# Unrolling the attention phase's chunk and step loops in Python, and feeding the gathers' row indices straight from the resident index tiles in attention and messages

A Trainium2 kernel in raw Bass, reviewed for correctness before it was run.

## The reference

~~~python
import numpy as np
import jax
import jax.numpy as jnp
def _softmax(x, axis=-1):
    return jax.nn.softmax(x, axis=axis)
def _gelu(x):
    return jax.nn.gelu(x, approximate=True)
def _silu(x):
    return jax.nn.silu(x)
def _sigmoid(x):
    return jax.nn.sigmoid(x)
def _layernorm(x, axis=-1, eps=1e-05):
    m = jnp.mean(x, axis=axis, keepdims=True)
    v = jnp.var(x, axis=axis, keepdims=True)
    return (x - m) / jnp.sqrt(v + eps)
def _scatter_add(tgt, idx, src, axis=0):
    return tgt.at[idx].add(src)
def _segment_sum(src, seg, n):
    return jax.ops.segment_sum(src, seg, n)
kernel_name = 'mk_gnn_preln_d2_gnn_r8_45853c'
def setup_inputs(seed: int=0):
    np.random.seed(seed)
    _w = jnp.asarray
    def _rec_inputs():
        import jax
        import jax.numpy as jnp
        _gk = jax.random.key(seed)
        x = -0.0005121 + 1.001 * jax.random.normal(jax.random.fold_in(_gk, 1), (6250, 64), jnp.float32)
        src = jax.random.randint(jax.random.fold_in(_gk, 2), (200000,), 0, 6250, jnp.int32)
        dst = jnp.minimum((6250 * jax.random.uniform(jax.random.fold_in(_gk, 3), (200000,)) ** 2.0).astype(jnp.int32), 49999)
        _o = jnp.argsort(dst, stable=True)
        src = src[_o]
        dst = dst[_o]
        edge_attr_64 = -8.16379e-05 + 0.999858 * jax.random.normal(jax.random.fold_in(_gk, 12), (200000, 64), jnp.float32)
        return (x, src, dst, edge_attr_64)
    x, src, dst, edge_attr_64 = _rec_inputs()
    def _L0_gnn_setup():
        import jax, jax.numpy as jnp
        import numpy as np
        N = 6250
        E = 100000
        DIN = 64
        DEMB = 64
        H = 4
        DH = DEMB // H
        DFFN = DIN
        SLOPE = 0.2
        key = jax.random.key(seed)
        ks = jax.random.split(key, 9)
        s = 0.05
        return {'node_attr': jax.random.normal(ks[0], (N, DIN), jnp.float32), 'edge_index': jax.random.randint(ks[1], (E, 2), 0, N, dtype=jnp.int32), 'Wl': jax.random.normal(ks[2], (DEMB, DIN), jnp.float32) * s, 'Wr': jax.random.normal(ks[3], (DEMB, DIN), jnp.float32) * s, 'att': jax.random.normal(ks[4], (1, H, DH), jnp.float32) * s, 'W1': jax.random.normal(ks[5], (DFFN, DEMB + DIN), jnp.float32) * s, 'b1': jnp.zeros((DFFN,), jnp.float32), 'W2': jax.random.normal(ks[6], (DEMB, DFFN), jnp.float32) * s, 'b2': jnp.zeros((DEMB,), jnp.float32)}
    _L0_gnn_all = _L0_gnn_setup()
    _L0_gnn_in = {k: v for k, v in _L0_gnn_all.items() if k in ('Wl', 'Wr', 'att', 'W1', 'b1', 'W2', 'b2')}
    del _L0_gnn_all
    def _L1_gnn_setup():
        import jax, jax.numpy as jnp
        import numpy as np
        N_NODES = 12500
        N_EDGES = 200000
        EMB = 64
        BN_EPS = 1e-05
        key = jax.random.key(seed)
        ks = jax.random.split(key, 8)
        node_feats = jax.random.normal(ks[0], (N_NODES, EMB), dtype=jnp.float32)
        edge_feats = jax.random.normal(ks[1], (N_EDGES, EMB), dtype=jnp.float32)
        src = jax.random.randint(ks[2], (N_EDGES,), 0, N_NODES, dtype=jnp.int32)
        dst = jax.random.randint(ks[3], (N_EDGES,), 0, N_NODES, dtype=jnp.int32)
        lim1 = 1.0 / np.sqrt(EMB)
        lim2 = 1.0 / np.sqrt(2 * EMB)
        W1 = jax.random.uniform(ks[4], (EMB, 2 * EMB), minval=-lim1, maxval=lim1, dtype=jnp.float32)
        b1 = jax.random.uniform(ks[5], (2 * EMB,), minval=-lim1, maxval=lim1, dtype=jnp.float32)
        W2 = jax.random.uniform(ks[6], (2 * EMB, EMB), minval=-lim2, maxval=lim2, dtype=jnp.float32)
        b2 = jax.random.uniform(ks[7], (EMB,), minval=-lim2, maxval=lim2, dtype=jnp.float32)
        bn_gamma = jnp.ones((EMB,), dtype=jnp.float32)
        bn_beta = jnp.zeros((EMB,), dtype=jnp.float32)
        return {'node_feats': node_feats, 'edge_feats': edge_feats, 'src': src, 'dst': dst, 'W1': W1, 'b1': b1, 'W2': W2, 'b2': b2, 'bn_gamma': bn_gamma, 'bn_beta': bn_beta}
    _L1_gnn_all = _L1_gnn_setup()
    _L1_gnn_in = {k: v for k, v in _L1_gnn_all.items() if k in ('W1', 'b1', 'W2', 'b2', 'bn_gamma', 'bn_beta')}
    del _L1_gnn_all
    return {'x': x, 'src': src, 'dst': dst, 'edge_attr_64': edge_attr_64, 'L0_gnn_Wl': _L0_gnn_in['Wl'], 'L0_gnn_Wr': _L0_gnn_in['Wr'], 'L0_gnn_att': _L0_gnn_in['att'], 'L0_gnn_W1': _L0_gnn_in['W1'], 'L0_gnn_b1': _L0_gnn_in['b1'], 'L0_gnn_W2': _L0_gnn_in['W2'], 'L0_gnn_b2': _L0_gnn_in['b2'], 'L1_gnn_W1': _L1_gnn_in['W1'], 'L1_gnn_b1': _L1_gnn_in['b1'], 'L1_gnn_W2': _L1_gnn_in['W2'], 'L1_gnn_b2': _L1_gnn_in['b2'], 'L1_gnn_bn_gamma': _L1_gnn_in['bn_gamma'], 'L1_gnn_bn_beta': _L1_gnn_in['bn_beta']}
def reference(x, src, dst, edge_attr_64, L0_gnn_Wl, L0_gnn_Wr, L0_gnn_att, L0_gnn_W1, L0_gnn_b1, L0_gnn_W2, L0_gnn_b2, L1_gnn_W1, L1_gnn_b1, L1_gnn_W2, L1_gnn_b2, L1_gnn_bn_gamma, L1_gnn_bn_beta):
    import jax
    import jax.numpy as jnp
    def _L0_gnn_ref(node_attr, edge_index, Wl, Wr, att, W1, b1, W2, b2):
        import jax, jax.numpy as jnp
        import numpy as np
        N = 6250
        E = 100000
        DIN = 64
        DEMB = 64
        H = 4
        DH = DEMB // H
        DFFN = DIN
        SLOPE = 0.2
        ngl = (node_attr @ Wl.T).reshape(N, H, DH)
        ngr = (node_attr @ Wr.T).reshape(N, H, DH)
        idx = jnp.concatenate([edge_index, edge_index[:, ::-1]], axis=0)
        src, dst = (idx[:, 0], idx[:, 1])
        gl = ngl[src]
        gr = ngr[dst]
        score = (att * jax.nn.leaky_relu(gl + gr, SLOPE)).sum(-1)
        m = jax.ops.segment_max(score, src, num_segments=N)
        ex = jnp.exp(score - m[src])
        denom = jax.ops.segment_sum(ex, src, num_segments=N)
        alpha = ex / (denom[src] + 1e-16)
        out = jax.ops.segment_sum(gr * alpha[:, :, None], src, num_segments=N)
        out = out.reshape(N, H * DH)
        h = jnp.concatenate([out, node_attr], axis=1)
        h = jax.nn.gelu(h @ W1.T + b1, approximate=False)
        return h @ W2.T + b2
    def _L1_gnn_ref(node_feats, edge_feats, src, dst, W1, b1, W2, b2, bn_gamma, bn_beta):
        import jax, jax.numpy as jnp
        import numpy as np
        N_NODES = 12500
        N_EDGES = 200000
        EMB = 64
        BN_EPS = 1e-05
        n_nodes = node_feats.shape[0]
        msg = node_feats[src] + edge_feats
        agg = jax.ops.segment_sum(msg, dst, num_segments=n_nodes)
        h = jax.nn.relu(agg @ W1 + b1) @ W2 + b2
        mean = jnp.mean(h, axis=0)
        var = jnp.mean(jnp.square(h - mean), axis=0)
        h = (h - mean) * jax.lax.rsqrt(var + BN_EPS) * bn_gamma + bn_beta
        return h
    edge_index_t = jnp.stack([src, dst], axis=1)
    h = jnp.maximum(_layernorm(x, axis=-1), 0.0)
    x = x + _L0_gnn_ref(h, edge_index_t, L0_gnn_Wl, L0_gnn_Wr, L0_gnn_att, L0_gnn_W1, L0_gnn_b1, L0_gnn_W2, L0_gnn_b2)
    h = jnp.maximum(_layernorm(x, axis=-1), 0.0)
    x = x + _L1_gnn_ref(h, edge_attr_64, src, dst, L1_gnn_W1, L1_gnn_b1, L1_gnn_W2, L1_gnn_b2, L1_gnn_bn_gamma, L1_gnn_bn_beta)
    return x
_drawn_inputs = setup_inputs
def setup_inputs(seed=0):
    import zlib
    import numpy as np
    out = dict(_drawn_inputs(seed))
    spreads = {'L0_gnn_b1': (0.0, 0.1),
     'L0_gnn_b2': (0.0, 0.1),
     'L1_gnn_bn_gamma': (1.0, 0.2),
     'L1_gnn_bn_beta': (0.0, 0.1)}
    factors = {'L0_gnn_Wl': 64.0,
     'L0_gnn_Wr': 2.783,
     'L0_gnn_att': 34.984,
     'L1_gnn_b1': 8.0,
     'L1_gnn_b2': 64.0}
    for name, (base, spread) in spreads.items():
        noise = np.random.default_rng([zlib.crc32(name.encode()), seed]).standard_normal(out[name].shape)
        drawn = base * np.exp(spread * noise) if base else spread * noise
        out[name] = jnp.asarray(drawn.astype(out[name].dtype))
    for name, factor in factors.items():
        out[name] = (out[name] * factor).astype(out[name].dtype)
    return out
~~~

## The kernel before

This version passed the check below.

Parts that the change does not touch are left out, as marked.

~~~python
from contextlib import ExitStack
import numpy as np
import concourse.bass as bass
from concourse import mybir
F32 = mybir.dt.float32
BF16 = mybir.dt.bfloat16
I32 = mybir.dt.int32
ALU = mybir.AluOpType
ACT = mybir.ActivationFunctionType
AX = mybir.AxisListType
P = 128
N, E, D = 6250, 200000, 64
HEADS = 4
DH = D // HEADS
SLOPE = 0.2
LN_EPS = 1e-5
BN_EPS = 1e-5
BLOCKS = -(-N // P)
LAST = N - (BLOCKS - 1) * P
EDGE_TILES = 16
EDGE_GROUP = EDGE_TILES * P
EDGE_GROUPS = -(-E // EDGE_GROUP)
FULL_EDGES = (EDGE_GROUPS - 1) * EDGE_GROUP
TAIL_PARTS = (E - FULL_EDGES) // EDGE_TILES
EDGE_COLS = EDGE_GROUPS * EDGE_TILES
FULL_COLS = EDGE_COLS - EDGE_TILES
GROUP_TILES = 4
GROUP = GROUP_TILES * P
LOG_P, LOG_ROW = 7, 12
ROW = 1 << LOG_ROW
SORT_LOG = LOG_P + LOG_ROW
NODE_BITS = 13
NODE_MASK = (1 << NODE_BITS) - 1
KEY_BIT = 1 << (2 * NODE_BITS + 1)
NO_KEY = float(np.array([KEY_BIT | ((1 << 2 * NODE_BITS) - 1)], np.int32).view(np.float32)[0])
CHUNKS = 13
CHUNK_ROWS = 32
GROUPS = 832
assert GROUPS * GROUP >= 2 * E + BLOCKS * (GROUP - 1) and GROUPS * GROUP <= 1 << SORT_LOG
TILES = GROUPS * GROUP_TILES
CHUNK_GROUPS = GROUPS // CHUNKS
CHUNK_TILES = TILES // CHUNKS
ROW_TILES = CHUNK_TILES // CHUNK_ROWS
SCAN = ROW_TILES * P
STEP_GROUPS = 2
STEP_TILES = STEP_GROUPS * GROUP_TILES
STEP = STEP_TILES * P
STEPS = GROUPS // STEP_GROUPS
CHUNK_STEPS = STEPS // CHUNKS
GATHER_SLOTS = 8
LAG = 4
PAD = GATHER_SLOTS * STEP_TILES
SORTED_STEPS = (1 << SORT_LOG) // STEP
FAR = 8192.0
BIG = 1e30
ACCW = DH + 1
SHIFT = 16384
def at_least(eng, sem, value):
    if isinstance(value, int) and value <= 0:
        return
    eng.wait_ge(sem, value)
def load_blocks(eng, tile, dram, sem):
    full = (BLOCKS - 1) * P
    eng.dma_start(tile[:, 0:BLOCKS - 1, :], dram[0:full, :].rearrange("(b p) f -> p b f", p=P)).then_inc(sem, 16)
    eng.dma_start(tile[0:LAST, BLOCKS - 1, :], dram[full:N, :]).then_inc(sem, 16)
def store_blocks(eng, dram, tile, sem):
    full = (BLOCKS - 1) * P
    eng.dma_start(dram[0:full, :].rearrange("(b p) f -> p b f", p=P), tile[:, 0:BLOCKS - 1, :]).then_inc(sem, 16)
    eng.dma_start(dram[full:N, :], tile[0:LAST, BLOCKS - 1, :]).then_inc(sem, 16)
class Chain:
    def __init__(self, eng, sem):
        self.eng, self.sem, self.n, self.turns = eng, sem, 0, 0
    def link(self, ins):
        self.n += 1
        ins.then_inc(self.sem, 1)
        self.eng.wait_ge(self.sem, self.turns + self.n)
class Memory:
    pass
def layernorm_steps(m, chain, dve, x, h, square, s_var, s_std, turn):
    chain.link(nc_reduce(dve, m.mean[:, :], x[:, :, :]))
    chain.link(dve.tensor_scalar(m.mean[:, :], m.mean[:, :], 1.0 / D, None, ALU.mult))
    spread = m.mean[:, :].unsqueeze(2).to_broadcast([P, BLOCKS, D])
    chain.link(dve.tensor_tensor(h[:, :, :], x[:, :, :], spread, ALU.subtract))
    chain.link(dve.tensor_tensor(square[:, :, :], h[:, :, :], h[:, :, :], ALU.mult))
    chain.link(nc_reduce(dve, m.var[:, :], square[:, :, :]))
    dve.tensor_scalar(m.var[:, :], m.var[:, :], 1.0 / D, LN_EPS, ALU.mult, ALU.add).then_inc(s_var, 1)
    dve.wait_ge(s_std, turn)
    chain.link(dve.reciprocal(m.rstd[:, :], m.rstd[:, :]))
    chain.link(dve.tensor_tensor(m.mean[:, :], m.rstd[:, :], m.rstd[:, :], ALU.mult))
# ... lines 90 to 96 left out
def build(nc, t, out, stop=None):
    with ExitStack() as whole:
        m = Memory()
        m.nc, m.t, m.out = nc, t, out
        def sb(name, shape, dt, ctx=whole):
            return ctx.enter_context(nc.sbuf_tensor(name, shape, dt))
        def sem(name):
            return whole.enter_context(nc.semaphore(name))
        m.sb, m.sem = sb, sem
        m.s_pool = sem("s_pool")
        m.bank = [whole.enter_context(nc.psum_tensor(f"bank{i}", [P, 512], F32)) for i in range(8)]
        m.gr_table = nc.dram_tensor("gr_table", (N, D), F32).ap()
        m.h2_table = nc.dram_tensor("h2_table", (N, D), F32).ap()
        m.gl_table = nc.dram_tensor("gl_table", (BLOCKS, P, D), F32).ap()
        m.gr_rows = nc.dram_tensor("gr_rows", (STEPS, P, STEP_TILES * D), F32).ap()
        m.place_rows = nc.dram_tensor("place_rows", (SORTED_STEPS, STEP), BF16).ap()
        m.pen_rows = nc.dram_tensor("pen_rows", (SORTED_STEPS, SCAN), BF16).ap()
# ... lines 114 to 176 left out
def prepare(m, ctx):
# ... lines 178 to 226 left out
    VECTOR_COUNTS = 28
    with nc.Block() as block:
# ... lines 229 to 243 left out
        def _(act):
# ... lines 245 to 255 left out
            ):
                act.dma_start(tile, dram).then_inc(s_weights, 16)
            act.wait_ge(s_var0, 1)
            nc.scalar.activation(m.rstd[:, :], m.var[:, :], ACT.Sqrt).then_inc(s_std0, 1)
# ... lines 260 to 274 left out
        def _(pool):
            pool.memset(m.ident[:, :], 0.0).then_inc(s_ident, 1)
            pool.iota(m.iota_row[:, :], [[1, P]], base=0, channel_multiplier=0,
                      allow_small_or_imprecise_dtypes=True).then_inc(s_const, 1)
            pool.iota(m.iota_node[:, :], [[P, BLOCKS]], base=0, channel_multiplier=1,
                      allow_small_or_imprecise_dtypes=True).then_inc(s_const, 1)
            pool.iota(iota_group[:, :], [[1, GROUPS]], base=0, channel_multiplier=0,
                      allow_small_or_imprecise_dtypes=True).then_inc(s_const, 1)
            pool.iota(ordinal[:, :], [[P, GROUP_TILES]], base=0, channel_multiplier=1,
                      allow_small_or_imprecise_dtypes=True).then_inc(s_const, 1)
            pool.iota(pad_key[:, :], [[1, BLOCKS]], base=0, channel_multiplier=0).then_inc(s_const, 1)
            pool.wait_ge(s_ident, 1)
# ... lines 287 to 291 left out
            pool.partition_all_reduce(spans[:, :, :].rearrange("p a g -> p (a g)"),
                                      span[:, :, :].rearrange("p a g -> p (a g)"), P,
                                      bass.bass_isa.ReduceOp.max).then_inc(s_spans, 1)
        @block.tensor
        def _(pe):
# ... lines 297 to 317 left out
            pe.wait_ge(s_cnt, 1)
            pe.matmul(bank[5][:, 0:BLOCKS], m.ones[:, :], below[:, :], start=True, stop=True).then_inc(s_cnt_ps, 1)
            pe.wait_ge(s_end, 1)
            pe.transpose(bank[6][0:BLOCKS, 0:P], ends[:, :], m.ident[:, :]).then_inc(s_end_ps, 1)
# ... lines 322 to 328 left out
        def _(dve):
# ... lines 330 to 359 left out
            c.link(nc_reduce(dve, span[:, 1, :], src_f[:, EDGE_COLS:].rearrange("p (g t) -> p g t", t=EDGE_TILES), ALU.min))
            dve.tensor_scalar(span[:, 1, :], span[:, 1, :], -1.0, None, ALU.mult).then_inc(s_span, 1)
            for b in range(VECTOR_COUNTS):
                c.link(dve.tensor_scalar(junk, src_f[:, :], float(P * (b + 1)), None, ALU.is_lt, ALU.add,
# ... lines 364 to 408 left out
            c.link(dve.tensor_copy(end_col[:, :], bank[6][0:BLOCKS, 0:1]))
            dve.tensor_scalar(past[:, :], iota_group[:, :], end_col[:, 0:1], None, ALU.is_ge).then_inc(s_past, 1)
            dve.wait_ge(s_past_ps, 1)
            half = GROUPS // 2
# ... lines 413 to 417 left out
def sort(m, ctx):
# ... lines 419 to 428 left out
    HALF = ROW // 2
# ... lines 430 to 524 left out
def decode(m, ctx, final):
# ... lines 526 to 542 left out
    rows = TILES // squares
    def tile_view(tile, k):
        return tile[:, 0:TILES].rearrange("p (r j) -> p j r", j=squares)[:, 4 * k:4 * k + 4, :]
    with nc.Block() as block:
        @block.sync
        def _(sp):
            sp.wait_ge(s_seg, 1)
            sp.dma_start(before[1:P, :], seg[0:P - 1, ROW - 1:ROW]).then_inc(s_before, 16)
            sp.wait_ge(s_place_r, 1)
            sp.dma_start(m.place_rows[:, :].rearrange("(p s) c -> p (s c)", p=P), place_r[:, :]).then_inc(s_rows, 16)
# ... lines 553 to 569 left out
        def _(dve):
# ... lines 571 to 583 left out
            c.link(dve.tensor_tensor(pad_f[:, 0:1], seg[:, 0:1], before[:, :], ALU.not_equal))
            dve.tensor_scalar(pen_r[:, :], pad_f[:, :], -BIG, None, ALU.mult).then_inc(s_pen_r, 1)
            dve.wait_ge(s_moved, 8)
            dve.wait_ge(s_pen_r, 1)
# ... lines 588 to 596 left out
def attention(m, ctx):
    nc, sb, sem, bank = m.nc, m.sb, m.sem, m.bank
    U = GATHER_SLOTS
    V = 4
    outer = CHUNK_STEPS // U
    SW = STEP_TILES * D
    PAIRS = STEP_TILES * HEADS
    rows = [sb(f"rows{k}", [P, STEP_TILES, D], F32, ctx) for k in range(U)]
    rows2 = [sb(f"rows_again{k}", [P, STEP_TILES, D], F32, ctx) for k in range(V)]
    stage = [sb(f"stage{k}", [P, STEP_TILES], I32, ctx) for k in range(U)]
    place_b = [sb(f"place_b{k}", [P, STEP], BF16, ctx) for k in range(V)]
    hot_t = [sb(f"hot_t{k}", [P, STEP], F32, ctx) for k in range(LAG)]
    gl_s = [sb(f"gl_step{k}", [P, STEP_GROUPS, D], F32, ctx) for k in range(U)]
    hot2 = [sb(f"hot_sum{k}", [P, STEP_TILES, P], BF16, ctx) for k in range(LAG)]
    fore = sb("fore", [P, SCAN], F32, ctx)
    z, leaky = (fore[:, i * SW:(i + 1) * SW].rearrange("p (g f) -> p g f", f=D) for i in range(2))
    wide = sb("wide", [P, SW + STEP_TILES * HEADS * ACCW], F32, ctx)
    top = wide[:, 0:SCAN]
    weighed = wide[:, 0:SW].rearrange("p (g f) -> p g f", f=D)
# ... lines 616 to 630 left out
    same = sb("same", [1, HEADS], F32, ctx)
    newer = sb("newer", [1, HEADS], F32, ctx)
    again = sb("again", [1, HEADS + 1], F32, ctx)
    again_all = sb("again_all", [P, HEADS + 1], F32, ctx)
    is_node = sb("is_node", [P, 1], F32, ctx)
    factor = sb("factor", [P, HEADS], F32, ctx)
    s_staged = sem("s_staged")
    s_pool = m.s_pool
    s_sp = sem("s_sp")
    s_gath = [sem(f"s_gath{k}") for k in range(U)]
    s_store = [sem(f"s_store{k}") for k in range(U)]
    s_load = [sem(f"s_load{k}") for k in range(V)]
    s_place = [sem(f"s_place{k}") for k in range(V)]
# ... lines 644 to 657 left out
    s_edge, s_edge_ps = sem("s_edge"), sem("s_edge_ps")
    s_inits, s_inits_ps = sem("s_inits"), sem("s_inits_ps")
    s_again_arg, s_again = sem("s_again_arg"), sem("s_again")
    s_arg, s_exp = sem("s_arg"), sem("s_exp")
    s_back_ps = sem("s_back_ps")
    s_weights_act, s_weights_dve = sem("s_weights_act"), sem("s_weights_dve")
    SCAN_LINKS = 24
    HALF = ROW_TILES // 2
    class Part:
        def __init__(self, c):
            known = isinstance(c, int)
            self.c = c
            self.score = not known or c < CHUNKS
            self.sum = not known or c >= 1
    def loop(eng, part, body):
        body(part, part.c * outer, True)
        with eng.Fori(part.c * outer + 1, part.c * outer + outer) as j:
            body(part, j, False)
    def walk(eng, turn):
        for c in range(2):
            turn(Part(c))
        with eng.Fori(2, CHUNKS) as c:
            turn(Part(c))
        turn(Part(CHUNKS))
    def sums_of(slot, i):
        return bank[4 + slot][:, i * 3 * HEADS * ACCW:(i + 1) * 3 * HEADS * ACCW]
    terms_by_tile = terms[:, :, :].rearrange("p (g h) w -> p g (h w)", h=HEADS)
    def place_loads(j, k):
        return (j * (U // V) + k // V + 1) * 16
    with nc.Block() as block:
        @block.gpsimd
        def _(pool):
            def body(j):
                for k in range(U):
                    q = U * j + k
                    at_least(pool, s_store[k], j * 16)
                    at_least(pool, s_z, q - U + 1)
                    pool.wait_ge(s_staged, q + 1)
                    pool.sem_inc(s_pool, 1)
                    for g in range(STEP_TILES):
                        pool.indirect_dma_start(rows[k][:, g, :], None, m.gr_table[:, :],
                                                bass.IndirectOffsetOnAxis(stage[k][:, g:g + 1], 0)).then_inc(s_gath[k], 16)
            body(0)
            with pool.Fori(1, CHUNKS * outer) as j:
                body(j)
        @block.sync
        def _(sp):
            def load_place(q, slot):
                at_least(sp, s_hot, q - V + 1)
                sp.dma_start(place_b[slot][:, :], m.place_rows[bass.ds(q, 1), :].to_broadcast([P, STEP])
                             ).then_inc(s_place[slot], 16)
            def load_left(q, slot):
                for i in range(STEP_GROUPS):
                    blk = sp.value_load(m.blk_i[0:1, bass.ds(q * STEP_GROUPS + i, 1)], min_val=0, max_val=BLOCKS - 1)
                    sp.dma_start(gl_s[slot][:, i, :], m.gl_table[bass.ds(blk, 1), :, :].rearrange("b p f -> p (b f)")
                                 ).then_inc(s_gl[slot], 16)
            def body(part, j, first):
                for k in range(U):
                    q, r = U * j + k, U * j + k - CHUNK_STEPS
# ... lines 717 to 721 left out
                    if part.score:
                        load_place(q + LAG + 2, (k + LAG + 2) % V)
                        load_left(q + LAG + 2, (k + LAG + 2) % U)
                        sp.wait_ge(s_gath[k], (j + 1) * 16 * STEP_TILES)
                        sp.dma_start(m.gr_rows[bass.ds(q, 1), :, :].rearrange("q p f -> p (q f)"),
                                     rows[k][:, :, :].rearrange("p g f -> p (g f)")).then_inc(s_store[k], 16)
            for q in range(LAG + 2):
                load_place(q, q % V)
                load_left(q, q)
            def turn(part):
                loop(sp, part, body)
                if part.score:
                    for k in range(U):
                        sp.wait_ge(s_store[k], (part.c * outer + outer) * 16)
                    sp.sem_inc(s_sp, 1)
            walk(sp, turn)
            for q in range(STEPS + LAG + 2 - V, STEPS + LAG + 2):
                sp.wait_ge(s_place[q % V], (q // V + 1) * 16)
                sp.wait_ge(s_gl[q % U], (q // U + 1) * 16 * STEP_GROUPS)
        @block.tensor
        def _(pe):
            def left(slot, loads):
                pe.wait_ge(s_gl[slot], loads * 16 * STEP_GROUPS)
                for g in range(STEP_TILES):
                    last = pe.matmul(bank[slot % LAG][:, g * D:(g + 1) * D], hot_t[slot % LAG][:, g * P:(g + 1) * P],
                                     gl_s[slot][:, g // GROUP_TILES, :], start=True, stop=True)
                return last
            def scatter(slot):
# ... lines 750 to 753 left out
                return last
            def body(part, j, first):
                for k in range(U):
                    q = U * j + k
# ... lines 758 to 766 left out
            def scan(part):
# ... lines 768 to 790 left out
                for g in range(ROW_TILES):
                    last = pe.transpose(bank[6 + g // HALF][:, g % HALF * P:(g % HALF + 1) * P],
                                        score_s[:, g * P:(g + 1) * P], m.ident[:, :])
                last.then_inc(s_back_ps, 1)
            for q in range(LAG):
                pe.wait_ge(s_hot, q + 1)
                left(q, 1).then_inc(s_step, 1)
            def turn(part):
                loop(pe, part, body)
                if part.score:
                    scan(part)
            walk(pe, turn)
        def half_of_weights(i):
            return (weights[:, :, :].rearrange("p (r g) h -> p g h r", g=ROW_TILES)[:, i * HALF:(i + 1) * HALF],
                    bank[6 + i][:, :].rearrange("p (g h r) -> p g h r", g=HALF, h=HEADS))
        @block.scalar
        def _(act):
            def load_pens(c):
                for h in range(HEADS):
                    act.dma_start(pen_s[h * CHUNK_ROWS:(h + 1) * CHUNK_ROWS, 0:SCAN],
                                  m.pen_rows[bass.ds(c * CHUNK_ROWS, CHUNK_ROWS), :]).then_inc(s_pens, 16)
            load_pens(0)
            def body(part, j, first):
                if not part.sum:
                    return
# ... lines 816 to 818 left out
                    nc.scalar.copy(parts[k % LAG][:, :, 0, :], terms_by_tile).then_inc(s_hi, 1)
                    act.wait_ge(s_rest, r + 1)
                    nc.scalar.copy(parts[k % LAG][:, :, 1, :], rest[:, :, :]).then_inc(s_mid, 1)
            def turn(part):
                c = part.c
                if part.sum:
                    loop(act, part, body)
                if not part.score:
                    return
                act.wait_ge(s_score, (c + 1) * CHUNK_STEPS)
                nc.scalar.copy(top[:, :].rearrange("p (g h r) -> p g h r", g=ROW_TILES, h=HEADS),
                               scores[:, :, :].rearrange("p (r g) h -> p g h r", g=ROW_TILES)
                               ).then_inc(s_sorted, 1)
                act.wait_ge(s_scores_ps, c + 1)
                nc.scalar.copy(score_s[:, 0:HALF * P], bank[6][:, :]).then_inc(s_score_s, 1)
                if part.sum:
                    act.wait_ge(s_again_arg, c)
                    nc.scalar.activation(again[:, 0:HEADS], again[:, 0:HEADS], ACT.Exp).then_inc(s_again, 1)
                act.wait_ge(s_arg, c + 1)
                nc.scalar.activation(score_s[:, :], score_s[:, :], ACT.Exp).then_inc(s_exp, 1)
                if not isinstance(c, int) or c + 1 < CHUNKS:
                    load_pens(c + 1)
                act.wait_ge(s_back_ps, c + 1)
                out, in_ = half_of_weights(0)
                nc.scalar.copy(out, in_).then_inc(s_weights_act, 1)
            walk(act, turn)
            act.wait_ge(s_pens, (CHUNKS + 1) * 16 * HEADS)
        @block.vector
        def _(dve):
            chain = Chain(dve, s_chain)
            att = m.att[:, :].unsqueeze(1).to_broadcast([P, STEP_TILES, D])
            places = m.iota_row[:, :].unsqueeze(1).to_broadcast([P, STEP_TILES, P])
            def hot_of(q, slot, place_slot, loads):
                dve.wait_ge(s_place[place_slot], loads)
                dve.tensor_scalar(hot_t[slot][:, :], place_b[place_slot][:, :], m.iota_node[:, 0:1], None, ALU.is_equal
                                  ).then_inc(s_hot, 1)
            def stage_of(k, q):
                return dve.tensor_scalar(stage[k][:, :], m.row_of[:, bass.ds(q * STEP_TILES, STEP_TILES)], 0.0, None,
                                         ALU.add)
            def accumulate(r, slot, i):
                blk = dve.value_load(m.blk_i[0:1, bass.ds(r * STEP_GROUPS + i, 1)], min_val=0, max_val=BLOCKS - 1)
                sums = m.acc[:, bass.ds(blk, 1), :, :].rearrange("p b w f -> p (b w f)")
                at_least(dve, s_acc, STEP_GROUPS * r + i)
                dve.tensor_tensor(sums, sums, sums_of(slot, i), ALU.add).then_inc(s_acc, 1)
            def body(part, j, first):
                for k in range(U):
                    q, r = U * j + k, U * j + k - CHUNK_STEPS
                    add = part.sum and not (first and k < LAG)
                    tile = q * STEP_TILES - part.c * CHUNK_TILES
                    if not isinstance(tile, int):
                        tile = nc.s_assert_within(tile, 0, CHUNK_TILES - STEP_TILES, skip_runtime_bounds_check_because=
                                                  "a chunk's steps are its tiles")
                    dve.wait_ge(s_step, q + 1)
                    if part.score:
                        dve.wait_ge(s_gath[k], (j + 1) * 16 * STEP_TILES)
                        dve.tensor_tensor(z[:, :, :], bank[k % LAG][:, 0:SW].rearrange("p (g f) -> p g f", f=D),
                                          rows[k][:, :, :], ALU.add).then_inc(s_z, 1)
                    if part.sum:
                        weight = weights[:, bass.ds(tile, STEP_TILES), :].rearrange("p g h -> p (g h)")
                        dve.wait_ge(s_load[k % V], place_loads(j - outer, k))
                        dve.tensor_tensor(terms[:, :, 0:DH],
                                          rows2[k % V][:, :, :].rearrange("p g (h f) -> p (g h) f", f=DH),
# ... lines 881 to 891 left out
                    if part.sum:
                        dve.wait_ge(s_hi, r + 1)
                        dve.tensor_tensor(rest[:, :, :], terms_by_tile, parts[k % LAG][:, :, 0, :], ALU.subtract
                                          ).then_inc(s_rest, 1)
                        at = m.place[:, bass.ds(r * STEP_TILES, STEP_TILES)].unsqueeze(2).to_broadcast([P, STEP_TILES, P])
                        dve.tensor_tensor(hot2[k % LAG][:, :, :], places, at, ALU.is_equal)
                    if part.score:
                        dve.wait_ge(s_leaky, q + 1)
                        dve.tensor_tensor(weighed[:, :, :], leaky[:, :, :], att, ALU.mult).then_inc(s_weighed, 1)
                        at_least(dve, s_gath[(k - 1) % U], (j + (k > 0)) * 16 * STEP_TILES)
                        stage_of((k - 1) % U, q + U - 1).then_inc(s_staged, 1)
                    if part.sum:
                        dve.wait_ge(s_mid, r + 1)
                        dve.tensor_tensor(parts[k % LAG][:, :, 2, :], rest[:, :, :], parts[k % LAG][:, :, 1, :], ALU.subtract
                                          ).then_inc(s_parts, 1)
                    if part.score:
                        dve.wait_ge(s_weighed, q + 1)
                        dve.sem_inc(s_dve_wait, 1)
                        nc_reduce(dve, scores[:, bass.ds(tile, STEP_TILES), :].rearrange("p g h -> p (g h)"),
                                  weighed[:, :, :].rearrange("p g (h f) -> p (g h) f", f=DH)).then_inc(s_score, 1)
            def scan(part):
                c = part.c
                down = slice(None, None, -1)
                dve.wait_ge(s_pens, (c + 1) * 16 * HEADS)
                dve.tensor_copy(edge_cols[:, 0:1], pen_s[:, 0:1])
                nc_reduce(dve, edge_cols[:, 1:2], pen_s[:, 1:SCAN], ALU.min)
                dve.wait_ge(s_scores_ps, c + 1)
                dve.tensor_copy(score_s[:, HALF * P:], bank[7][:, :]).then_inc(s_score_s, 1)
                dve.wait_ge(s_score_s, 2 * (c + 1))
                chain.link(dve.tensor_tensor_scan(fore[:, :], pen_s[:, 0:SCAN], score_s[:, :], -BIG, ALU.add, ALU.max))
# ... lines 922 to 948 left out
                before = inits[:, 1, :].rearrange("p (h r) -> p h r", h=HEADS)[:, :, 0:CHUNK_ROWS - 1]
                dve.tensor_tensor(before, before, back[:, :, 1:], ALU.add).then_inc(s_inits, 1)
                chain.link(dve.tensor_copy(latest[:, :, 0], ahead[:, :, CHUNK_ROWS]))
                dve.wait_ge(s_inits_ps, c + 1)
# ... lines 953 to 969 left out
                        [P, 3, HEADS, ACCW]), ALU.mult))
                dve.wait_ge(s_back_ps, c + 1)
                out, in_ = half_of_weights(1)
                dve.tensor_copy(out, in_).then_inc(s_weights_dve, 1)
                dve.wait_ge(s_weights_dve, c + 1)
                dve.wait_ge(s_weights_act, c + 1)
            for k in range(U - 1):
                stage_of(k, k).then_inc(s_staged, 1)
            chain.link(dve.memset(m.acc[:, :, :, :], 0.0))
            dve.memset(pen_s[:, SCAN:SCAN + 1], 0.0)
            dve.memset(least[:, :, :], -BIG)
            dve.memset(latest[:, :, :], -BIG)
            dve.memset(link[:, :, :], -BIG)
            chain.link(dve.memset(inits[:, :, :], -BIG))
            for q in range(LAG):
                hot_of(q, q, q % V, (q // V + 1) * 16)
            def turn(part):
                c = part.c
                loop(dve, part, body)
                if part.sum:
                    for i in range(LAG):
                        dve.wait_ge(s_step, c * CHUNK_STEPS + CHUNK_STEPS + i + 1)
                        for g in range(STEP_GROUPS):
                            accumulate((c - 1) * CHUNK_STEPS + CHUNK_STEPS - LAG + i, i, g)
                    dve.wait_ge(s_acc, c * CHUNK_GROUPS)
                if part.score:
                    before = chain.n
                    if not isinstance(c, int):
                        chain.turns = (c - 2) * SCAN_LINKS
                    scan(part)
                    if part.sum:
                        assert chain.n - before == SCAN_LINKS, chain.n - before
            walk(dve, turn)
def attention_nodes(m, ctx):
    nc, sb, sem, bank = m.nc, m.sb, m.sem, m.bank
    share = sb("share", [P, BLOCKS * HEADS], F32, ctx)
    mixed = sb("mixed", [P, BLOCKS, D], F32, ctx)
    mixed_t = [sb(f"mixed_t{i}", [D, 512], F32, ctx) for i in range(2)]
    normed_t = [sb(f"normed_t{i}", [D, 512], F32, ctx) for i in range(2)]
# ... lines 1009 to 1020 left out
    with nc.Block() as block:
        @block.gpsimd
        def _(pool):
            pool.iota(m.nodes[:, :], [[1, BLOCKS * P]], base=0, channel_multiplier=0,
                      allow_small_or_imprecise_dtypes=True).then_inc(s_layer1, 1)
            pool.memset(m.agg[:, :, :, :], 0.0).then_inc(s_layer1, 1)
            pool.tensor_copy(m.dst_f[:, :], m.dst[:, :]).then_inc(s_layer1, 1)
# ... lines 1028 to 1036 left out
        def _(pe):
# ... lines 1038 to 1045 left out
            def hidden(r):
# ... lines 1047 to 1051 left out
                pe.matmul(hid, m.w1t_out[:, :], mixed_t[r % 2][:, 0:n * P], start=True, stop=False)
                pe.matmul(hid, m.w1t_h[:, :], normed_t[r % 2][:, 0:n * P], start=False, stop=True).then_inc(s_hid_ps, 1)
            def output(r):
                n = rounds[r][1]
# ... lines 1056 to 1116 left out
def messages(m, ctx):
    nc, sb, sem, bank = m.nc, m.sb, m.sem, m.bank
    attrs = m.t["edge_attr_64"]
    U, V = 6, 3
    HALF = EDGE_TILES // 2
    HALVES = 2 * EDGE_GROUPS
    SW = HALF * D
    rows = [sb(f"message{k}", [P, HALF, D], F32, ctx) for k in range(U)]
    edge = [sb(f"edge{k}", [P, 2, HALF, D], F32, ctx) for k in range(V)]
    stage = [sb(f"edge_stage{k}", [P, HALF], I32, ctx) for k in range(U)]
    hot = [sb(f"edge_hot{k}", [P, HALF, P], BF16, ctx) for k in range(4)]
    hot_more = sb("edge_hot_more", [P, 2, HALF, P], BF16, ctx)
    parts = [sb(f"edge_parts{k}", [P, HALF, 3, D], BF16, ctx) for k in range(4)]
    s_staged, s_pool = sem("s_edge_staged"), m.s_pool
    s_gath = [sem(f"s_edge_gath{k}") for k in range(U)]
    s_edge = [sem(f"s_edge{k}") for k in range(V)]
    s_message = sem("s_message")
    s_hi, s_rest, s_mid, s_parts = sem("s_edge_hi"), sem("s_edge_rest"), sem("s_edge_mid"), sem("s_edge_parts")
    s_first_ps = sem("s_edge_first_ps")
    s_hot = sem("s_edge_hot")
    s_sum_ps = sem("s_edge_sum_ps")
    s_agg = sem("s_agg")
    s_rel = sem("s_dst_rel")
    def steps_before(eng, g):
        return eng.value_load(m.step_of[0:1, g:g + 1], min_val=0, max_val=BLOCKS * EDGE_GROUPS)
    def message_of(h):
        return bank[4 + h % 2][:, 0:SW].rearrange("p (t f) -> p t f", f=D)
    with nc.Block() as block:
        @block.gpsimd
        def _(pool):
            for h in range(HALVES):
                k = h % U
                at_least(pool, s_message, h - U + 1)
                pool.wait_ge(s_staged, h + 1)
                pool.sem_inc(s_pool, 1)
                for e in range(HALF):
                    pool.indirect_dma_start(rows[k][:, e, :], None, m.h2_table[:, :],
                                            bass.IndirectOffsetOnAxis(stage[k][:, e:e + 1], 0)).then_inc(s_gath[k], 16)
        @block.sync
        def _(sp):
            full = attrs[0:FULL_EDGES, :].rearrange("(g p t) f -> g p (t f)", p=P, t=EDGE_TILES)
            tail = attrs[FULL_EDGES:E, :].rearrange("(p t) f -> p (t f)", t=EDGE_TILES)
            for g in range(EDGE_GROUPS):
                k = g % V
                at_least(sp, s_message, 2 * (g - V + 1))
                if g == EDGE_GROUPS - 1:
                    sp.dma_start(edge[k][0:TAIL_PARTS, :, :, :].rearrange("p a t f -> p (a t f)"), tail).then_inc(s_edge[k], 16)
# ... lines 1164 to 1167 left out
        def _(pe):
# ... lines 1169 to 1174 left out
            for g in range(EDGE_GROUPS):
# ... lines 1176 to 1178 left out
                pe.wait_ge(s_parts, 2 * g + 2)
                scatter(bank[g % 2], hot[(2 * g + 1) % 4], 2 * g + 1, False, True).then_inc(s_first_ps, 1)
                with pe.If_lt(pe.to_reg(before), pe.to_reg(end)), pe.Fori(before, end) as r:
                    pe.wait_ge(s_hot, r + 1)
                    scatter(bank[2], hot_more[:, 0, :, :], 2 * g, True, False)
                    scatter(bank[2], hot_more[:, 1, :, :], 2 * g + 1, False, True).then_inc(s_sum_ps, 1)
                before = end
        @block.scalar
        def _(act):
            for h in range(HALVES):
                act.wait_ge(s_message, h + 1)
                nc.scalar.copy(parts[h % 4][:, :, 0, :], message_of(h)).then_inc(s_hi, 1)
                act.wait_ge(s_rest, h + 1)
                nc.scalar.copy(parts[h % 4][:, :, 1, :], message_of(h)).then_inc(s_mid, 1)
        @block.vector
        def _(dve):
            def stage_of(k, h):
                return dve.tensor_scalar(stage[k][:, :], m.src[:, h * HALF:(h + 1) * HALF], 0.0, None, ALU.add)
            def hot_of(out, numbers, to, n):
                return dve.tensor_tensor(out, numbers.unsqueeze(1).to_broadcast([P, n, P]),
                                         to.unsqueeze(2).to_broadcast([P, n, P]), ALU.is_equal)
            def add_first(g, steps):
                blk = dve.value_load(m.first_of[0:1, g:g + 1], min_val=0, max_val=BLOCKS - 1)
                sums = m.agg[:, bass.ds(blk, 1), :, :].rearrange("p b w f -> p (b w f)")
                dve.wait_ge(s_agg, steps + g + 1)
                dve.wait_ge(s_first_ps, g + 1)
                dve.tensor_tensor(sums, sums, bank[g % 2][:, 0:3 * D], ALU.add).then_inc(s_agg, 1)
            for k in range(U - 1):
                stage_of(k, k).then_inc(s_staged, 1)
            dve.tensor_copy(bank[3][:, 0:P], m.iota_row[:, :]).then_inc(s_rel, 1)
            to_first = m.dst_f[:, :].rearrange("p (g t) -> p g t", t=EDGE_TILES)
            dve.tensor_tensor(to_first, to_first,
                              m.first_all[:, :].unsqueeze(2).to_broadcast([P, EDGE_GROUPS, EDGE_TILES]),
                              ALU.subtract).then_inc(s_rel, 1)
            dve.wait_ge(s_rel, 2)
            dve.sem_inc(s_agg, 1)
            before = steps_before(dve, 0)
            for g in range(EDGE_GROUPS):
                for way in range(2):
                    h = 2 * g + way
                    k = h % U
                    message, piece = message_of(h), parts[h % 4]
                    if h + U - 1 < HALVES:
                        at_least(dve, s_gath[(h - 1) % U], ((h - 1) // U + 1) * 16 * HALF)
                        stage_of((h - 1) % U, h + U - 1).then_inc(s_staged, 1)
                    dve.wait_ge(s_edge[g % V], (g // V + 1) * 16)
                    dve.wait_ge(s_gath[k], (h // U + 1) * 16 * HALF)
                    dve.tensor_tensor(message, rows[k][:, :, :], edge[g % V][:, way, :, :], ALU.add).then_inc(s_message, 1)
                    hot_of(hot[h % 4][:, :, :], bank[3][:, 0:P], m.dst_f[:, h * HALF:(h + 1) * HALF], HALF)
                    dve.wait_ge(s_hi, h + 1)
                    dve.tensor_tensor(message, message, piece[:, :, 0, :], ALU.subtract).then_inc(s_rest, 1)
                    if g and not way:
                        add_first(g - 1, before)
                    dve.wait_ge(s_mid, h + 1)
# ... lines 1233 to 1250 left out
def message_nodes(m, ctx):
# ... lines 1252 to 1270 left out
    with nc.Block() as block:
        @block.tensor
        def _(pe):
# ... lines 1274 to 1287 left out
            def output(r):
# ... lines 1289 to 1292 left out
                pe.matmul(bank[4 + r % 2][0:D, 0:n * P], m.w2_l1[:, :], hidden_t[r % 2][:, 0:n * P], start=True,
                          stop=True).then_inc(s_y_ps, 1)
            pe.wait_ge(s_whole, 1)
            for r in range(len(rounds) + 2):
# ... lines 1297 to 1368 left out
        def _(sp):
            sp.wait_ge(s_add, len(turns))
            store_blocks(sp, m.out, m.x, s_out)
            sp.wait_ge(s_out, 32)
_INS = ['x', 'src', 'dst', 'edge_attr_64', 'L0_gnn_Wl', 'L0_gnn_Wr', 'L0_gnn_att', 'L0_gnn_W1', 'L0_gnn_b1',
        'L0_gnn_W2', 'L0_gnn_b2', 'L1_gnn_W1', 'L1_gnn_b1', 'L1_gnn_W2', 'L1_gnn_b2', 'L1_gnn_bn_gamma',
        'L1_gnn_bn_beta']
def kernel(**inputs):
# ... lines 1377 to 1380 left out
    for name in _INS:
        a = np.ascontiguousarray(inputs[name])
        arrays[f"in_{name}"] = a
        t[name] = nc.dram_tensor(f"in_{name}", a.shape, mybir.dt.from_np(a.dtype), kind="ExternalInput").ap()
    out = nc.dram_tensor("out_0", (N, D), F32, kind="ExternalOutput").ap()
# ... lines 1386 to 1389 left out
~~~

## The change

The attention phase replaces its per-engine hardware loops with Python loops, so that every step index, semaphore target and slice computed from the loop counters is a constant. With constant columns, the indirect gathers can take their offsets directly from `m.row_of` and `m.src`. The small `stage` tiles, the Vector copies that filled them and the `s_staged` handshake are removed in both phases. The chain's turn offset, the fixed scan link count and the surplus penalty load all existed for the runtime loops, and they go too.

~~~diff
--- before.py
+++ after.py
@@ -68,13 +68,13 @@
     eng.dma_start(dram[0:full, :].rearrange("(b p) f -> p b f", p=P), tile[:, 0:BLOCKS - 1, :]).then_inc(sem, 16)
     eng.dma_start(dram[full:N, :], tile[0:LAST, BLOCKS - 1, :]).then_inc(sem, 16)
 class Chain:
     def __init__(self, eng, sem):
-        self.eng, self.sem, self.n, self.turns = eng, sem, 0, 0
+        self.eng, self.sem, self.n = eng, sem, 0
     def link(self, ins):
         self.n += 1
         ins.then_inc(self.sem, 1)
-        self.eng.wait_ge(self.sem, self.turns + self.n)
+        self.eng.wait_ge(self.sem, self.n)
 class Memory:
     pass
 def layernorm_steps(m, chain, dve, x, h, square, s_var, s_std, turn):
     chain.link(nc_reduce(dve, m.mean[:, :], x[:, :, :]))
@@ -602,9 +602,8 @@
     SW = STEP_TILES * D
     PAIRS = STEP_TILES * HEADS
     rows = [sb(f"rows{k}", [P, STEP_TILES, D], F32, ctx) for k in range(U)]
     rows2 = [sb(f"rows_again{k}", [P, STEP_TILES, D], F32, ctx) for k in range(V)]
-    stage = [sb(f"stage{k}", [P, STEP_TILES], I32, ctx) for k in range(U)]
     place_b = [sb(f"place_b{k}", [P, STEP], BF16, ctx) for k in range(V)]
     hot_t = [sb(f"hot_t{k}", [P, STEP], F32, ctx) for k in range(LAG)]
     gl_s = [sb(f"gl_step{k}", [P, STEP_GROUPS, D], F32, ctx) for k in range(U)]
     hot2 = [sb(f"hot_sum{k}", [P, STEP_TILES, P], BF16, ctx) for k in range(LAG)]
@@ -633,9 +632,8 @@
     again = sb("again", [1, HEADS + 1], F32, ctx)
     again_all = sb("again_all", [P, HEADS + 1], F32, ctx)
     is_node = sb("is_node", [P, 1], F32, ctx)
     factor = sb("factor", [P, HEADS], F32, ctx)
-    s_staged = sem("s_staged")
     s_pool = m.s_pool
     s_sp = sem("s_sp")
     s_gath = [sem(f"s_gath{k}") for k in range(U)]
     s_store = [sem(f"s_store{k}") for k in range(U)]
@@ -660,26 +658,20 @@
     s_again_arg, s_again = sem("s_again_arg"), sem("s_again")
     s_arg, s_exp = sem("s_arg"), sem("s_exp")
     s_back_ps = sem("s_back_ps")
     s_weights_act, s_weights_dve = sem("s_weights_act"), sem("s_weights_dve")
-    SCAN_LINKS = 24
     HALF = ROW_TILES // 2
     class Part:
         def __init__(self, c):
-            known = isinstance(c, int)
             self.c = c
-            self.score = not known or c < CHUNKS
-            self.sum = not known or c >= 1
-    def loop(eng, part, body):
-        body(part, part.c * outer, True)
-        with eng.Fori(part.c * outer + 1, part.c * outer + outer) as j:
-            body(part, j, False)
-    def walk(eng, turn):
-        for c in range(2):
+            self.score = c < CHUNKS
+            self.sum = c >= 1
+    def loop(part, body):
+        for i in range(outer):
+            body(part, part.c * outer + i, i == 0)
+    def walk(turn):
+        for c in range(CHUNKS + 1):
             turn(Part(c))
-        with eng.Fori(2, CHUNKS) as c:
-            turn(Part(c))
-        turn(Part(CHUNKS))
     def sums_of(slot, i):
         return bank[4 + slot][:, i * 3 * HEADS * ACCW:(i + 1) * 3 * HEADS * ACCW]
     terms_by_tile = terms[:, :, :].rearrange("p (g h) w -> p g (h w)", h=HEADS)
     def place_loads(j, k):
@@ -691,15 +683,15 @@
                 for k in range(U):
                     q = U * j + k
                     at_least(pool, s_store[k], j * 16)
                     at_least(pool, s_z, q - U + 1)
-                    pool.wait_ge(s_staged, q + 1)
                     pool.sem_inc(s_pool, 1)
                     for g in range(STEP_TILES):
+                        tile = q * STEP_TILES + g
                         pool.indirect_dma_start(rows[k][:, g, :], None, m.gr_table[:, :],
-                                                bass.IndirectOffsetOnAxis(stage[k][:, g:g + 1], 0)).then_inc(s_gath[k], 16)
-            body(0)
-            with pool.Fori(1, CHUNKS * outer) as j:
+                                                bass.IndirectOffsetOnAxis(m.row_of[:, tile:tile + 1], 0)
+                                                ).then_inc(s_gath[k], 16)
+            for j in range(CHUNKS * outer):
                 body(j)
         @block.sync
         def _(sp):
             def load_place(q, slot):
@@ -728,14 +720,14 @@
             for q in range(LAG + 2):
                 load_place(q, q % V)
                 load_left(q, q)
             def turn(part):
-                loop(sp, part, body)
+                loop(part, body)
                 if part.score:
                     for k in range(U):
                         sp.wait_ge(s_store[k], (part.c * outer + outer) * 16)
                     sp.sem_inc(s_sp, 1)
-            walk(sp, turn)
+            walk(turn)
             for q in range(STEPS + LAG + 2 - V, STEPS + LAG + 2):
                 sp.wait_ge(s_place[q % V], (q // V + 1) * 16)
                 sp.wait_ge(s_gl[q % U], (q // U + 1) * 16 * STEP_GROUPS)
         @block.tensor
@@ -795,12 +787,12 @@
             for q in range(LAG):
                 pe.wait_ge(s_hot, q + 1)
                 left(q, 1).then_inc(s_step, 1)
             def turn(part):
-                loop(pe, part, body)
+                loop(part, body)
                 if part.score:
                     scan(part)
-            walk(pe, turn)
+            walk(turn)
         def half_of_weights(i):
             return (weights[:, :, :].rearrange("p (r g) h -> p g h r", g=ROW_TILES)[:, i * HALF:(i + 1) * HALF],
                     bank[6 + i][:, :].rearrange("p (g h r) -> p g h r", g=HALF, h=HEADS))
         @block.scalar
@@ -821,9 +813,9 @@
                     nc.scalar.copy(parts[k % LAG][:, :, 1, :], rest[:, :, :]).then_inc(s_mid, 1)
             def turn(part):
                 c = part.c
                 if part.sum:
-                    loop(act, part, body)
+                    loop(part, body)
                 if not part.score:
                     return
                 act.wait_ge(s_score, (c + 1) * CHUNK_STEPS)
                 nc.scalar.copy(top[:, :].rearrange("p (g h r) -> p g h r", g=ROW_TILES, h=HEADS),
@@ -835,15 +827,15 @@
                     act.wait_ge(s_again_arg, c)
                     nc.scalar.activation(again[:, 0:HEADS], again[:, 0:HEADS], ACT.Exp).then_inc(s_again, 1)
                 act.wait_ge(s_arg, c + 1)
                 nc.scalar.activation(score_s[:, :], score_s[:, :], ACT.Exp).then_inc(s_exp, 1)
-                if not isinstance(c, int) or c + 1 < CHUNKS:
+                if c + 1 < CHUNKS:
                     load_pens(c + 1)
                 act.wait_ge(s_back_ps, c + 1)
                 out, in_ = half_of_weights(0)
                 nc.scalar.copy(out, in_).then_inc(s_weights_act, 1)
-            walk(act, turn)
-            act.wait_ge(s_pens, (CHUNKS + 1) * 16 * HEADS)
+            walk(turn)
+            act.wait_ge(s_pens, CHUNKS * 16 * HEADS)
         @block.vector
         def _(dve):
             chain = Chain(dve, s_chain)
             att = m.att[:, :].unsqueeze(1).to_broadcast([P, STEP_TILES, D])
@@ -851,11 +843,8 @@
             def hot_of(q, slot, place_slot, loads):
                 dve.wait_ge(s_place[place_slot], loads)
                 dve.tensor_scalar(hot_t[slot][:, :], place_b[place_slot][:, :], m.iota_node[:, 0:1], None, ALU.is_equal
                                   ).then_inc(s_hot, 1)
-            def stage_of(k, q):
-                return dve.tensor_scalar(stage[k][:, :], m.row_of[:, bass.ds(q * STEP_TILES, STEP_TILES)], 0.0, None,
-                                         ALU.add)
             def accumulate(r, slot, i):
                 blk = dve.value_load(m.blk_i[0:1, bass.ds(r * STEP_GROUPS + i, 1)], min_val=0, max_val=BLOCKS - 1)
                 sums = m.acc[:, bass.ds(blk, 1), :, :].rearrange("p b w f -> p (b w f)")
                 at_least(dve, s_acc, STEP_GROUPS * r + i)
@@ -864,11 +853,8 @@
                 for k in range(U):
                     q, r = U * j + k, U * j + k - CHUNK_STEPS
                     add = part.sum and not (first and k < LAG)
                     tile = q * STEP_TILES - part.c * CHUNK_TILES
-                    if not isinstance(tile, int):
-                        tile = nc.s_assert_within(tile, 0, CHUNK_TILES - STEP_TILES, skip_runtime_bounds_check_because=
-                                                  "a chunk's steps are its tiles")
                     dve.wait_ge(s_step, q + 1)
                     if part.score:
                         dve.wait_ge(s_gath[k], (j + 1) * 16 * STEP_TILES)
                         dve.tensor_tensor(z[:, :, :], bank[k % LAG][:, 0:SW].rearrange("p (g f) -> p g f", f=D),
@@ -897,10 +883,8 @@
                         dve.tensor_tensor(hot2[k % LAG][:, :, :], places, at, ALU.is_equal)
                     if part.score:
                         dve.wait_ge(s_leaky, q + 1)
                         dve.tensor_tensor(weighed[:, :, :], leaky[:, :, :], att, ALU.mult).then_inc(s_weighed, 1)
-                        at_least(dve, s_gath[(k - 1) % U], (j + (k > 0)) * 16 * STEP_TILES)
-                        stage_of((k - 1) % U, q + U - 1).then_inc(s_staged, 1)
                     if part.sum:
                         dve.wait_ge(s_mid, r + 1)
                         dve.tensor_tensor(parts[k % LAG][:, :, 2, :], rest[:, :, :], parts[k % LAG][:, :, 1, :], ALU.subtract
                                           ).then_inc(s_parts, 1)
@@ -972,10 +956,8 @@
                 out, in_ = half_of_weights(1)
                 dve.tensor_copy(out, in_).then_inc(s_weights_dve, 1)
                 dve.wait_ge(s_weights_dve, c + 1)
                 dve.wait_ge(s_weights_act, c + 1)
-            for k in range(U - 1):
-                stage_of(k, k).then_inc(s_staged, 1)
             chain.link(dve.memset(m.acc[:, :, :, :], 0.0))
             dve.memset(pen_s[:, SCAN:SCAN + 1], 0.0)
             dve.memset(least[:, :, :], -BIG)
             dve.memset(latest[:, :, :], -BIG)
@@ -984,23 +966,18 @@
             for q in range(LAG):
                 hot_of(q, q, q % V, (q // V + 1) * 16)
             def turn(part):
                 c = part.c
-                loop(dve, part, body)
+                loop(part, body)
                 if part.sum:
                     for i in range(LAG):
                         dve.wait_ge(s_step, c * CHUNK_STEPS + CHUNK_STEPS + i + 1)
                         for g in range(STEP_GROUPS):
                             accumulate((c - 1) * CHUNK_STEPS + CHUNK_STEPS - LAG + i, i, g)
                     dve.wait_ge(s_acc, c * CHUNK_GROUPS)
                 if part.score:
-                    before = chain.n
-                    if not isinstance(c, int):
-                        chain.turns = (c - 2) * SCAN_LINKS
                     scan(part)
-                    if part.sum:
-                        assert chain.n - before == SCAN_LINKS, chain.n - before
-            walk(dve, turn)
+            walk(turn)
 def attention_nodes(m, ctx):
     nc, sb, sem, bank = m.nc, m.sb, m.sem, m.bank
     share = sb("share", [P, BLOCKS * HEADS], F32, ctx)
     mixed = sb("mixed", [P, BLOCKS, D], F32, ctx)
@@ -1122,13 +1099,12 @@
     HALVES = 2 * EDGE_GROUPS
     SW = HALF * D
     rows = [sb(f"message{k}", [P, HALF, D], F32, ctx) for k in range(U)]
     edge = [sb(f"edge{k}", [P, 2, HALF, D], F32, ctx) for k in range(V)]
-    stage = [sb(f"edge_stage{k}", [P, HALF], I32, ctx) for k in range(U)]
     hot = [sb(f"edge_hot{k}", [P, HALF, P], BF16, ctx) for k in range(4)]
     hot_more = sb("edge_hot_more", [P, 2, HALF, P], BF16, ctx)
     parts = [sb(f"edge_parts{k}", [P, HALF, 3, D], BF16, ctx) for k in range(4)]
-    s_staged, s_pool = sem("s_edge_staged"), m.s_pool
+    s_pool = m.s_pool
     s_gath = [sem(f"s_edge_gath{k}") for k in range(U)]
     s_edge = [sem(f"s_edge{k}") for k in range(V)]
     s_message = sem("s_message")
     s_hi, s_rest, s_mid, s_parts = sem("s_edge_hi"), sem("s_edge_rest"), sem("s_edge_mid"), sem("s_edge_parts")
@@ -1146,13 +1122,13 @@
         def _(pool):
             for h in range(HALVES):
                 k = h % U
                 at_least(pool, s_message, h - U + 1)
-                pool.wait_ge(s_staged, h + 1)
                 pool.sem_inc(s_pool, 1)
                 for e in range(HALF):
+                    tile = h * HALF + e
                     pool.indirect_dma_start(rows[k][:, e, :], None, m.h2_table[:, :],
-                                            bass.IndirectOffsetOnAxis(stage[k][:, e:e + 1], 0)).then_inc(s_gath[k], 16)
+                                            bass.IndirectOffsetOnAxis(m.src[:, tile:tile + 1], 0)).then_inc(s_gath[k], 16)
         @block.sync
         def _(sp):
             full = attrs[0:FULL_EDGES, :].rearrange("(g p t) f -> g p (t f)", p=P, t=EDGE_TILES)
             tail = attrs[FULL_EDGES:E, :].rearrange("(p t) f -> p (t f)", t=EDGE_TILES)
@@ -1191,10 +1167,8 @@
                 act.wait_ge(s_rest, h + 1)
                 nc.scalar.copy(parts[h % 4][:, :, 1, :], message_of(h)).then_inc(s_mid, 1)
         @block.vector
         def _(dve):
-            def stage_of(k, h):
-                return dve.tensor_scalar(stage[k][:, :], m.src[:, h * HALF:(h + 1) * HALF], 0.0, None, ALU.add)
             def hot_of(out, numbers, to, n):
                 return dve.tensor_tensor(out, numbers.unsqueeze(1).to_broadcast([P, n, P]),
                                          to.unsqueeze(2).to_broadcast([P, n, P]), ALU.is_equal)
             def add_first(g, steps):
@@ -1202,10 +1176,8 @@
                 sums = m.agg[:, bass.ds(blk, 1), :, :].rearrange("p b w f -> p (b w f)")
                 dve.wait_ge(s_agg, steps + g + 1)
                 dve.wait_ge(s_first_ps, g + 1)
                 dve.tensor_tensor(sums, sums, bank[g % 2][:, 0:3 * D], ALU.add).then_inc(s_agg, 1)
-            for k in range(U - 1):
-                stage_of(k, k).then_inc(s_staged, 1)
             dve.tensor_copy(bank[3][:, 0:P], m.iota_row[:, :]).then_inc(s_rel, 1)
             to_first = m.dst_f[:, :].rearrange("p (g t) -> p g t", t=EDGE_TILES)
             dve.tensor_tensor(to_first, to_first,
                               m.first_all[:, :].unsqueeze(2).to_broadcast([P, EDGE_GROUPS, EDGE_TILES]),
@@ -1217,11 +1189,8 @@
                 for way in range(2):
                     h = 2 * g + way
                     k = h % U
                     message, piece = message_of(h), parts[h % 4]
-                    if h + U - 1 < HALVES:
-                        at_least(dve, s_gath[(h - 1) % U], ((h - 1) // U + 1) * 16 * HALF)
-                        stage_of((h - 1) % U, h + U - 1).then_inc(s_staged, 1)
                     dve.wait_ge(s_edge[g % V], (g // V + 1) * 16)
                     dve.wait_ge(s_gath[k], (h // U + 1) * 16 * HALF)
                     dve.tensor_tensor(message, rows[k][:, :, :], edge[g % V][:, way, :, :], ALU.add).then_inc(s_message, 1)
                     hot_of(hot[h % 4][:, :, :], bank[3][:, 0:P], m.dst_f[:, h * HALF:(h + 1) * HALF], HALF)
~~~

## The check

The check is the build for the chip, then a run in the instruction-level simulator with its race detector on. The run must end, and the outputs must be finite and agree with the reference within bounds. The ways it can end:

A. it passes
B. a data race: two accesses to the same memory (SBUF, PSUM or DRAM) that nothing orders, a PSUM bank conflict among them
C. a semaphore race: a wait that different increments can meet, or an increment or clear that is not ordered with a wait and can change what the wait sees
D. deadlock or hang: instructions wait on each other for ever, whether the build finds the cycle, the simulator stops, or the run times out
E. NaN or inf turns up in an output or on the way
F. wrong values: finite, but they differ from the reference by more than the check allows
G. a read of memory that was never written or still holds another tile's data, or an access out of bounds
H. the build refuses the kernel: no space, an operand or instruction that the hardware rules do not allow, or a check of the builder such as low-precision accumulation
I. the chip stops the program with an error

## The review, before the run

**Trip counts.** `outer = CHUNK_STEPS // U = 32 // 8 = 4`. The old walk ran c = 0, 1, then 2..12 in a loop, then 13. `range(CHUNKS + 1)` gives the same fourteen turns. `loop` calls `body` with j = 4c..4c+3 and `first` only at i = 0, as before. The pool runs j = 0..51, which is 416 steps. All `loop` and `walk` callers shown (sync, tensor, scalar, vector) have the new signature.

**Chain.** Each `link` adds one to `s_chain` and waits for the running total. With every scan unrolled, `self.n` is the true count, so `turns` is not needed. A left-out use of `turns` elsewhere would matter, but only attention is seen setting it.

**Penalty loads.** Before, `load_pens` ran 1 + 2 + 11 = 14 times and the last wait was `(CHUNKS + 1) * 16 * HEADS`. Now it runs for chunks 0..12, which is 13 times. The wait is `CHUNKS * 16 * HEADS` = 832, and 13·4·16 = 832. Vector's last wait, `(c + 1) * 16 * HEADS` at c = 12, is also 832.

**Attention `rows[k]`.**
- Pool writes it; Vector (`z`) and the sync store read it.
- A gather for step q waits `s_store[k] >= j*16` and `s_z >= q - U + 1`, so both readers of q−8 have finished. `s_staged` added nothing for this buffer.
- Both consumers wait for the full `(j + 1) * 16 * STEP_TILES` on `s_gath[k]`. The next increments on that semaphore start only after both have passed, so no early increment can satisfy a wait.
- The deleted `at_least(dve, s_gath[(k - 1) % U], ...)` repeated a wait Vector had already made at the previous step.

**Messages `rows[k]`.** `at_least(pool, s_message, h - U + 1)` orders the overwrite after the add, and the add waited for the whole gather. This holds for all 196 halves.

**Transitive order lost with `s_staged`.** Sync's refill of `gl_s` for q+6 overwrites q−2. It follows `load_place`, which waits `s_hot >= q + 3`. The hot tile for q+2 reuses the slot of q−2, so Vector should have waited for the matmul of q−2 before it. Staging is not on that path.

**Index tiles.** No shown line of attention writes `m.row_of`, and none of messages writes `m.src`; the in-place update there is on `m.dst_f`. Their writers are in earlier blocks. Other engines already read earlier blocks' results at the start of attention without a wait: `value_load(m.blk_i...)` on sync, and `load_pens(0)` on scalar. The pool therefore relies on the same block boundary. The highest column read is 3327 in `row_of` and 1567 in `m.src`, both inside.

**Gather backlog.** The pool may now run 8 steps ahead instead of 7, which is 64 gathers. That is about 64·128/16 = 512 data descriptors per engine and side, plus 64 completions, or 576. At 16 bytes each this is 9 KiB, against the 16 KiB per partition that the Trainium skill's "Debugging Trainium Hangs" page gives for the descriptor carveout.

**Build.** Sync now traces 844 `value_load` calls and Vector 844 in attention. The messages phase already traces nearly two hundred on Vector in straight-line code, so registers are evidently reused. Integer indices through `bass.ds` were already exercised by the first body of c = 0, 1 and 13. SBUF use falls. The `s_gath` peak is unchanged: it reaches 52·128 = 6656.

**Numerics.** Adding 0.0 to node numbers below 6250 is exact, so the removed copy changed no index value.

**Least trust.** The least trusted place is the dtype of `m.row_of`, because its declaration is left out. `stage` was I32, and the copy would have converted a float source silently. If `row_of` were F32, the gather would read float bits as rows, or the build would refuse it. `m.src` had the same add although it feeds from int32 input, and `m.dst` next to it needs a separate `dst_f` float copy. This suggests the add was a plain copy and both tiles are I32. Next comes program size: 3328 static gathers in attention plus 1568 in messages.

Chances: A 72%, B 5%, C 3%, D 5%, E 1%, F 3%, G 4%, H 6%, I 1%.

Forecast: A

## The result

The version passed the check. It also gave the right result on a Trainium2 chip.

## Which parts matter

Each of these was run through the same check:

- the change without its part at lines 72 to 637 (from `self.eng, self.sem, self.n, self.turns = eng, sem, 0, 0`) of the kernel before: passed the check

## Why

The change passes because what it deletes was repeated by another wait, served only the staging copies, or was needed only by the runtime loops.

**Gather buffers in attention.** The pool overwrites `rows[k]` for step q. Its readers in the shown lines are the Vector add into `z` and the sync store to `m.gr_rows`. Two waits remain: `at_least(pool, s_store[k], j * 16)` and `at_least(pool, s_z, q - U + 1)`. Both readers of step q−8 are therefore finished. Without the first wait, a gather could land under a store still reading. Without the second, it could land under the add.

**Index tiles.** The old `stage[k]` was rewritten every eight steps, so Vector had to know the previous gather had finished reading it. That was the job of the deleted wait on `s_gath[(k - 1) % U]`. The new offset `m.row_of[:, tile:tile + 1]` is a constant column, and no shown line of attention rewrites `m.row_of`. `m.src` is likewise only read in the shown part of messages; the in-place subtraction is on `m.dst_f`. The hazard is gone along with the wait. Had an index tile been rewritten within its phase, removing the handshake could have opened a race (not run).

**First gathers.** The pool used to wait for Vector's first staging copy. It now has no semaphore wait before its first gathers, so their indices, source tables and reused memory depend on the end of the earlier block. `load_pens(0)` and the sync engine's first `value_load` already start that way. The race detector accepted the new start. The lines that fill `m.row_of` are left out.

**Dtype.** The staging copy could have hidden a conversion into I32. The declaration of `m.row_of` is left out. The pass shows that it serves directly as an index.

**Columns.** The old staging ran to step 415 + 7 = 422. The new gathers stop at step 415, column 3327, so they reach no further than before. In messages the last column is 195·8 + 7 = 1567.

**Counts.** Penalty loads fall from 14 to 13. At 64 each the total is 832, and the closing wait is now `CHUNKS * 16 * HEADS` = 832. Keeping `CHUNKS + 1` would ask for 896, and the scalar engine would never finish (not run). Keeping `pool.wait_ge(s_staged, q + 1)` with its producer gone would stop the pool at its first step (not run).

**Chain.** In the unrolled code each `link` is really traced, so `self.n` is the whole count. An offset of 24 per turn on top of it would make Vector wait for increments only its own later instructions give (not run).

**The run with a part left out.** Leaving out the part at lines 72 to 637, whose pieces are `turns` in `Chain`, the attention `stage` tiles and `s_staged`, also passes; `SCAN_LINKS` and the loop helpers lie after that span. It fits the reading that `turns` stays 0 and the unused tile and semaphore are harmless. So neither the space nor the semaphore freed in attention was needed for the pass. It does not isolate the direct gathers.

**Not settled.** Consumers of `s_pool` and other left-out waits cannot be traced. No run separates the messages half from the attention half, and none shows a change in speed.

## On a chip

The result above reports a right answer on a Trainium2 chip. The Trainium skill's "Debugging Trainium Hangs" page names too many descriptors for the Pool queue's 16 KiB per partition carveout as a cause of hangs, and the pool may now run one step further ahead; nothing shown says whether the simulator models that limit. How the much longer static program fares in instruction fetch and time also rests on nothing shown.

## The review in hindsight

The forecast was right. What decided it was checking each purpose of `s_staged` separately: the overwrite of `rows[k]` is held by `s_store` and `s_z`, the deleted `s_gath` wait repeated one made at the previous step, and no shown line of either phase rewrites the index tiles. The 13·4·16 = 832 count closed one possible hang.

The doubt about the dtype of `m.row_of` was sensible, since its declaration is left out, and it was argued from `m.src` and `m.dst_f` rather than assumed away.

There are two real gaps. The review asked whether the pool's earlier start is safe only for the index tiles. The first gathers also read `m.gr_table` or `m.h2_table` and write `rows` in memory that an earlier phase may have used; these depend on the same block boundary and deserved a line. The backlog sum also sets 9 KiB for one engine against a limit stated per partition, which assumes each engine's ring takes one partition's share. That mapping was not shown.

## What to carry to other kernels

When a handshake is removed together with a staging buffer, list everything the handshake ordered: the data buffer, the staging buffer, the start of the phase and any conversion in the copy. Find another line that covers each, or show that the hazard itself has gone. When hardware loops become Python loops, recount every total that had a surplus trip or a turn offset, and check that the closing waits equal the new number of increments.
